# A change to a kernel

A Trainium2 kernel in raw Bass. Each change is traced through the code before it is run; then its result is given, and at the end why.

## The inputs

From the reference program:

~~~python
kernel_name = 'mk_pixart_seq_d2_seqx_r8_73e909'
~~~

The reference program's inputs, by name, type and shape:

~~~text
x: float32 [2, 512, 128]
ctx_1024: float32 [2, 77, 128]
cond_1024: float32 [2, 128]
L0_xcond_ln1_g: float32 [128]
L0_xcond_ln1_b: float32 [128]
L0_xcond_aff1_w: float32 [128, 256]
L0_xcond_aff1_b: float32 [256]
L0_xcond_ln2_g: float32 [128]
L0_xcond_ln2_b: float32 [128]
L0_xcond_aff2_w: float32 [128, 256]
L0_xcond_aff2_b: float32 [256]
L0_xcond_sa_qw: float32 [128, 128]
L0_xcond_sa_qb: float32 [128]
L0_xcond_sa_kw: float32 [128, 128]
L0_xcond_sa_kb: float32 [128]
L0_xcond_sa_vw: float32 [128, 128]
L0_xcond_sa_vb: float32 [128]
L0_xcond_sa_ow: float32 [128, 128]
L0_xcond_sa_ob: float32 [128]
L0_xcond_ca_qw: float32 [128, 128]
L0_xcond_ca_qb: float32 [128]
L0_xcond_ca_kw: float32 [128, 128]
L0_xcond_ca_kb: float32 [128]
L0_xcond_ca_vw: float32 [128, 128]
L0_xcond_ca_vb: float32 [128]
L0_xcond_ca_ow: float32 [128, 128]
L0_xcond_ca_ob: float32 [128]
L0_xcond_ffn_w1: float32 [128, 512]
L0_xcond_ffn_b1: float32 [512]
L0_xcond_ffn_w2: float32 [512, 128]
L0_xcond_ffn_b2: float32 [128]
L1_xcond_ln_gamma: float32 [128]
L1_xcond_ln_beta: float32 [128]
L1_xcond_Wq: float32 [128, 128]
L1_xcond_Wk: float32 [128, 128]
L1_xcond_Wv: float32 [128, 128]
L1_xcond_router_W: float32 [384, 3]
L1_xcond_router_b: float32 [3]
L1_xcond_e_w1: float32 [3, 384, 256]
L1_xcond_e_b1: float32 [3, 256]
L1_xcond_e_w2: float32 [3, 256, 128]
L1_xcond_e_b2: float32 [3, 128]
L1_xcond_gate_w1: float32 [384, 128]
L1_xcond_gate_b1: float32 [128]
L1_xcond_gate_w2: float32 [128, 128]
L1_xcond_gate_b2: float32 [128]
L1_xcond_out_w: float32 [128, 128]
L1_xcond_out_b: float32 [128]
~~~

## The kernel

This version passes the check below. Parts that the changes do not touch are left out, as marked.

~~~python
from contextlib import ExitStack
import concourse.bass as bass
from concourse import mybir
F32 = mybir.dt.float32
BF16 = mybir.dt.bfloat16
ALU = mybir.AluOpType
ACT = mybir.ActivationFunctionType
AX = mybir.AxisListType
B, L, D = 2, 512, 128
H, DH = 16, 8
LC = 77
DFF = 512
P = 128
QT = L // P
E, RH = 3, 256
RC = RH // P
NE = E * RC + 1
NF = DFF // P
EPS = 1e-5
SCALE = 1.0 / (DH ** 0.5)
SCALE1 = D ** -0.5
HEADS = 4
GROUPS = H // HEADS
PARTS = 3
Q_RUNS = [(0, 3), (1, 2), (2, 1)]
K_RUNS = [(None, 3), (None, 2), (None, 1)]
STACK_DMAS = 16 * 3
STRIP_DMAS = 16 * 2
DIRECT_DMAS = 16 * 12
STACK = 6 * DH
STRIP = 64
VECTORS = [("ln1_g", 1), ("ln1_b", 1), ("aff1_b", 2), ("ln2_g", 1), ("ln2_b", 1), ("aff2_b", 2),
           ("sa_qb", 1), ("sa_kb", 1), ("sa_vb", 1), ("sa_ob", 1), ("ca_qb", 1), ("ca_kb", 1),
           ("ca_vb", 1), ("ca_ob", 1), ("ffn_b1", DFF // P), ("ffn_b2", 1), ("ln_gamma", 1),
           ("ln_beta", 1), ("e_b1", E * RC), ("gate_b1", 1), ("gate_b2", 1), ("out_b", 1),
           ("cond", B)]
EARLY = [("vec", sum(n for _, n in VECTORS)), ("aff1_w", 2 * D), ("sa_qw", D), ("sa_kw", D),
         ("sa_vw", D)]
LATE = [("ctxT", B * LC), ("ca_kw", D), ("ca_vw", D), ("Wk", D), ("WqT", D), ("Wv", D),
        ("sa_ow", D), ("ca_qw", D), ("ca_ow", D), ("aff2_w", 2 * D), ("ffn_w1", DFF),
        ("ffn_w2", DFF), ("router_W", 3 * E), ("e_w1", 3 * E * RH), ("e_w2", E * RC * D),
        ("gate_w1", 3 * D), ("gate_w2", D), ("out_w", D)]
def places(fields):
    at, out = 0, {}
    for name, n in fields:
        out[name] = at
        at += n
    return out, at
VEC_AT, _ = places(VECTORS)
EARLY_AT, EARLY_N = places(EARLY)
LATE_AT, LATE_N = places(LATE)
SELF, CROSS = 0, 1
TWO_ONES = 1 + 0x3F80 / 2 ** 23
EVENTS = (4 * QT, 4)
WARM = 8
ROUND = ("M", 0, 1, "M", "V", "M", 2, "M", 3)
WITH_V = ROUND.index("V")
END = len(ROUND) - 1
HIDDEN_RING = (3, 6)
RING = 2 * GROUPS
def plan():
    steps = []
    pairs = [[(kind, b, g) for g in range(2 * r, 2 * r + 2)]
             for kind, b, r in ((SELF, 0, 0), (SELF, 0, 1), (SELF, 1, 0), (CROSS, 0, 0), (CROSS, 0, 1),
                                (SELF, 1, 1), (CROSS, 1, 0), (CROSS, 1, 1))]
    units = [unit for pair in pairs for unit in pair]
    rounds = [(u, kt) for u in units for kt in range(QT if u[0] == SELF else 1)]
    first_round = {u: n for n, (u, kt) in enumerate(rounds) if kt == 0}
    reached = {u for u in units if u[0] == SELF}
    todo = {u: list(range(EVENTS[u[0]])) for u in units}
    due = {}
    def maxima(n=1):
        for _ in range(n):
            ready = sorted((u for u in reached if todo[u]), key=lambda u: (u[0] == SELF, units.index(u)))
            if ready:
                u = ready[0]
                steps.append(("maxima", u, todo[u].pop(0)))
                if not todo[u]:
                    steps.append(("split",) + u)
    def put(n, place, *what):
        due.setdefault((n, place), []).extend(what)
    maxima(EVENTS[SELF])
    steps.append(("mrows",) + units[0])
    for _ in range(WARM):
        maxima()
        steps.append(("warm",))
    for n, (unit, kt) in enumerate(rounds):
        kind, b, g = unit
        if unit == (CROSS, 1, 0):
            due.clear()
            steps += [("values",) + rounds[n - 1] + (n - 1,), ("gather", SELF, 1, 1)]
            steps += [("ffn1", 0, 0), ("natural", SELF, 1, 1), ("normalise", SELF, 1, 1), ("ffn1", 0, 1)]
            steps += [("turn", SELF, 1), ("ffn1", 0, 2), ("project", SELF, 1), ("residual", SELF, 1)]
            steps += [("ffn1", 0, 3), ("queries", 1), ("rests", 1)]
            steps += [("ffn2", 0, c) for c in range(NF)]
            steps += [("norm", 1, 0), ("norm_back", 1, 0), ("context", 0), ("hidden_x", 0, 0)]
            steps += [("context_probs", 0), ("hidden_x", 0, 1), ("context_value", 0)]
            steps += [("hidden_ev", 0, 0), ("router", 0), ("hidden_ev", 0, 1)]
            reached |= {u for u in units if u[:2] == (CROSS, 1)}
            for c in range(2, NE):
                steps += hidden(0, c, c + 1)
                if c == 2:
                    steps += [("router_probs", 0)]
                maxima(EVENTS[CROSS])
                if c >= 3:
                    steps += [("mrows", CROSS, 1, c - 3)]
        if kt == (QT if kind == SELF else 1) - 1 and g % 2 == 1:
            r = g // 2
            put(n + 1, WITH_V + 1, ("gather", kind, b, r))
            put(n + 1, END, ("natural", kind, b, r))
            put(n + 2, 0, ("normalise", kind, b, r))
            if r == 1:
                put(n + 2, WITH_V - 1, ("turn", kind, b))
                put(n + 2, END, ("project", kind, b))
                put(n + 3, 0, ("residual", kind, b))
                if kind == SELF:
                    put(n + 3, 3, ("queries", b))
                    put(n + 3, WITH_V + 1, ("rests", b))
                    put(n + 6, 4, ("reach", b))
                else:
                    put(n + 4, 0, ("norm", 0, b))
                    put(n + 5, END, ("norm_back", 0, b))
        ahead = rounds[n + 2][0] if n + 2 < len(rounds) else unit
        if n + 2 < len(rounds) and rounds[n + 2][1] == 0 and ahead[0] + ahead[1] < 2:
            put(n, WITH_V + 1, ("mrows",) + ahead)
        for place, token in enumerate(ROUND):
            for step in due.pop((n, place), []):
                if step[0] == "reach":
                    reached |= {u for u in units if u[:2] == (CROSS, step[1])}
                else:
                    steps.append(step)
            if token == "M":
                maxima()
            elif token == "V" and n and unit != (CROSS, 1, 0):
                steps.append(("values",) + rounds[n - 1] + (n - 1,))
            elif token == "V":
                if n == 0:
                    steps += [("warm",)] * 2
            else:
                steps.append(("scores", unit, kt, n, token))
                steps.append(("exps", unit, kt, n, token))
    steps += [("values",) + rounds[-1] + (len(rounds) - 1,), ("gather", CROSS, 1, 1), ("spread", 0)]
    steps += [("natural", CROSS, 1, 1), ("normalise", CROSS, 1, 1), ("combine", 0, 0)]
    steps += [("turn", CROSS, 1), ("combine", 0, 1), ("project", CROSS, 1), ("residual", CROSS, 1)]
    steps += [("combine", 0, 2), ("norm", 0, 1)]
    steps += [("combine", 0, c) for c in range(3, E * RC)] + [("norm_back", 0, 1), ("routed", 0)]
    steps += [("ffn1", 1, c) for c in range(NF)] + [("out", 0)]
    steps += [("ffn2", 1, c) for c in range(NF)] + [("norm", 1, 1), ("norm_back", 1, 1)]
    steps += [("context", 1)] + [("hidden_x", 1, c) for c in range(4)]
    steps += [("context_probs", 1), ("hidden_x", 1, 4), ("context_value", 1), ("hidden_x", 1, 5)]
    steps += [("hidden_ev", 1, 0), ("router", 1)] + [("hidden_ev", 1, c) for c in range(1, 4)]
    steps += [("router_probs", 1), ("hidden_ev", 1, 4), ("hidden_ev", 1, 5)] + hidden(1, 6, NE)
    steps += [("spread", 1)] + [("combine", 1, c) for c in range(E * RC)] + [("routed", 1), ("out", 1)]
    return steps
def hidden(b, first, end):
    return [(half, b, c) for c in range(first, end) for half in ("hidden_x", "hidden_ev")]
def counts(steps):
    seen, out = {}, []
    for s in steps:
        k = s[0]
        out.append(seen.get(k, 0))
        seen[k] = out[-1] + 1
    return out
def block_program(nc, x_nat, x_T, early, late, router_b, e_b2, out_T):
    steps = plan()
    nth = counts(steps)
    TURNS = {"mrows": "mT_out", "natural": "o_out", "turn": "oT_out", "project": "x_out",
             "queries": "rest_qx", "norm": "n_normed", "norm_back": "nT_out0"}
    bank_reader, before = [], None
    for st, n in zip(steps, nth):
        turn = st[0] in TURNS and (not st[0].startswith("norm") or st[1:] == (0, 0)) and st[0] != "normalise"
        bank_reader.append((turn, before))
        if turn:
            before = (TURNS[st[0]], n + 1)
    event_at, ev = {}, 0
    for s in steps:
        if s[0] == "maxima":
            event_at[s[1:]] = ev
            ev += 1
    norm_nth = {s[1:]: nth[i] for i, s in enumerate(steps) if s[0] == "norm"}
    fill_nth = {s[1:]: nth[i] for i, s in enumerate(steps) if s[0] == "gather"}
    turn_nth = {s[1:]: nth[i] for i, s in enumerate(steps) if s[0] == "turn"}
    normalise_nth = {s[1:]: nth[i] for i, s in enumerate(steps) if s[0] == "normalise"}
    residual_nth = {s[1:]: nth[i] for i, s in enumerate(steps) if s[0] == "residual"}
    ROUNDS = sum(s[0] == "scores" for s in steps) // HEADS
    CROSS_1 = ROUNDS - GROUPS
    split_nth = {s[1:]: nth[i] for i, s in enumerate(steps) if s[0] == "split"}
    mrows_nth = {s[1:]: nth[i] for i, s in enumerate(steps) if s[0] == "mrows"}
    queries_nth = {s[1]: nth[i] for i, s in enumerate(steps) if s[0] == "queries"}
    with ExitStack() as ctx:
        def sb(name, shape, dt=F32):
            return ctx.enter_context(nc.sbuf_tensor(name, shape, dt))
        def psum(name, shape, dt=F32):
            return ctx.enter_context(nc.psum_tensor(name, shape, dt))
        def sem(name):
            return ctx.enter_context(nc.semaphore(name))
        xn = sb("xn", [P, B * QT, D])
        xT = sb("xT", [P, B, L])
        w_early = sb("w_early", [P, EARLY_N])
        w_late = sb("w_late", [P, LATE_N])
        rb_row = sb("rb_row", [1, E])
        b2_rows = sb("b2_rows", [E, D])
        ident = sb("ident", [P, P])
        ident16 = sb("ident16", [P, P], BF16)
        ones_row = sb("ones_row", [1, P])
        pick = sb("pick", [E, E, P])
        half = sb("half", [P, B * QT])
        stats = sb("stats", [P, B * QT, 6])
        mv = sb("mv", [P, B * QT, 2])
        rstd = sb("rstd", [P, B * QT])
        aff = sb("aff", [P, 2, 2, B])
        lnA = sb("lnA", [P, 2, B])
        lnB = sb("lnB", [P, 2, B])
        normed = sb("normed", [P, B * QT, D])
        xnT = sb("xnT", [P, B, L])
        QS = sb("QS", [P, B, H // 2, L], BF16)
        KS = sb("KS", [P, B, H // 2, L], BF16)
        QX = sb("QX", [P, B, H // 2, L], BF16)
        KX = sb("KX", [P, H // 2, B * LC], BF16)
        part = sb("part", [P, 2, PARTS, L], BF16)
        rest = sb("rest", [P, 2, L])
        partx = sb("partx", [P, PARTS, B * LC], BF16)
        restx = sb("restx", [P, B * LC])
        VS = sb("VS", [P, B * QT, H, 32])
        VX = sb("VX", [LC, B, H, 32])
        PT = sb("PT", [P, 2, HEADS, L])
        negm = sb("negm", [P, RING, QT, 2, 2])
        mrest = sb("mrest", [P, RING, QT, 2, 2])
        mpart = sb("mpart", [P, RING, QT, 2, PARTS, 2], BF16)
        mT = sb("mT", [PARTS * HEADS, 2, L], BF16)
        U = sb("U", [P, 2, L])
        rden = sb("rden", [P, 2, QT, 8])
        O = sb("O", [P, B, QT, D])
        OT = sb("OT", [P, L])
        csa = sb("csa", [P, 2])
        kT1 = sb("kT1", [P, B * LC])
        kfold = sb("kfold", [P, B * LC])
        v1 = sb("v1", [LC, B, D])
        hbias = sb("hbias", [P, E * RC + 1, B])
        rbias = sb("rbias", [P, B, E])
        hT = VS[:, :, :, :].rearrange("p (b a) h c -> p b (a h c)", b=B).rearrange("p b (f t) -> p b f t", t=L)
        s1 = sb("s1", [P, B, QT, LC])
        mx1 = sb("mx1", [P, B, QT])
        sum1 = sb("sum1", [P, B, QT])
        rec1 = sb("rec1", [P, B, QT])
        p1T = sb("p1T", [LC, B, L])
        evT = sb("evT", [P, B, L])
        lg = sb("lg", [P, B, QT, E])
        rmx = sb("rmx", [P, B, QT])
        rsum = sb("rsum", [P, B, QT])
        rrec = sb("rrec", [P, B, QT])
        prT = sb("prT", [E, B, L])
        eh = sb("eh", [P, B, E * RC + 1, L])
        rtT = PT[:, 0, 0:2, :]
        gT = PT[:, 0, 2:4, :]
        dT = PT[:, 1, 0:2, :]
        S = psum("S", [P, 3, 512])
        ST = psum("ST", [P, 3, 512])
        UP = psum("UP", [P, 512])
        MB = psum("MB", [P, 512])
        MB16 = MB[:, :].bitcast(BF16)
        def bank(b, i):
            return [ST[:, 0, :], ST[:, 1, :], ST[:, 2, :], UP[:, :],
                    S[:, 0, :], S[:, 1, :], S[:, 2, :], MB[:, :]][4 * b + i]
        def norm_bank(site, b, i):
            return MB[:, :] if (site, b) == (0, 0) else bank(b, i)
        def hidden_bank(b, c):
            if b == 0:
                return bank(0, c % HIDDEN_RING[0])
            return [bank(0, 2), bank(0, 3), bank(0, 0), bank(0, 1), bank(1, 0), bank(1, 1)][c % HIDDEN_RING[1]]
        scr_q = nc.dram_tensor("scr_q", [B, 6, P, L], BF16, kind="Internal").ap()
        scr_k = nc.dram_tensor("scr_k", [B, 6, P, L], BF16, kind="Internal").ap()
        scr_kx = nc.dram_tensor("scr_kx", [6, P, B * LC], BF16, kind="Internal").ap()
        def ve(name, i=0, n=1):
            at = EARLY_AT["vec"] + VEC_AT[name] + i
            return w_early[:, at:at + n]
        def we(name, i=0, n=D):
            at = EARLY_AT[name] + i * D
            return w_early[:, at:at + n]
        def wl(name, i=0, n=D):
            at = LATE_AT[name] + i * D
            return w_late[:, at:at + n]
        names = """ld_x ld_early ld_xT ld_late ld_small consts ones_set zeros_set
            aff_ready aff_out stats_out rstd_in rstd_out bn_out normed_out normT_ready xnT_out0 xnT_out1
            q_ready k_ready v_ready q1_out k1_out v_out q2_out k2_out rest_q rest_k q3_out k3_out
            stack_q0 stack_q1 stack_k0 stack_k1 stack_kx strips_0 strips_1 strips_qx0 strips_qx1
            ctx_ready ctx_v_ready kx1_out kx_rest kx2_out kx3_out strips_kx vx_out kT1_out v1_out
            mod_step kfold_out small_ready small_out
            s_ready max_out negm_out mp1 mp2 mparts mrows_ready mT_out mrows_in0 mrows_in1
            st_ready exp_out u_ready u_out nat_ready rden_out o_out turn_ready oT_out
            proj_ready x_out qx_ready qx1_out rest_qx qx2_out qx3_out
            n_ready n_stats n_aggr n_var n_rstd n_normed nT_ready nT_out0 nT_out1
            f_ready f_out f2_ready x3_out l_s_ready l_max l_sub l_exp l_sum l_rec l_p l_pT l_pT_out
            l_ev l_ev_out r_ready r_lg r_mx r_sub r_exp r_sum r_rec r_p r_pT r_pT_out
            e_ready e_out pb_ready e_scaled e2_ready rt_out g2_ready g_out d_ready d_out y_out
            stored""".split()
        s = {n: sem(n) for n in names}
        block = ctx.enter_context(nc.Block())
        @block.sync
        def _(sp):
            sp.dma_start(xn[:, :, :], x_nat).then_inc(s["ld_x"], 16)
            sp.dma_start(w_early[:, :], early).then_inc(s["ld_early"], 16)
            sp.dma_start(w_late[:, :], late).then_inc(s["ld_late"], 16)
            sp.dma_start(xT[:, :, :], x_T).then_inc(s["ld_xT"], 16)
            sp.dma_start(rb_row[:, :], router_b).then_inc(s["ld_small"], 16)
            sp.dma_start(b2_rows[:, :], e_b2).then_inc(s["ld_small"], 16)
            def stack(scr, dense, runs, done):
                at = 0
                for first, times in runs:
                    if first is None:
                        src = dense[:, 0:times, :]
                    else:
                        src = dense[:, first:first + 1, :].to_broadcast([P, times, dense.shape[2]])
                    sp.dma_start(scr[at:at + times].rearrange("i p t -> p i t"), src).then_inc(done, 16)
                    at += times
            def strips(dst, scr, done):
                for q in range(2):
                    sp.dma_start(dst[STRIP * q:STRIP * q + STACK].rearrange("p k t -> p (k t)"),
                                 scr[:, 64 * q:64 * q + 64, :].rearrange("i (d k) t -> i d (k t)", d=DH)
                                 ).then_inc(done, 16)
            for b in range(B):
                sp.wait_ge(s["q3_out"], b + 1)
                stack(scr_q[b], part[:, 0, :, :], Q_RUNS, s[f"stack_q{b}"])
                sp.wait_ge(s["k3_out"], b + 1)
                stack(scr_k[b], part[:, 1, :, :], K_RUNS, s[f"stack_k{b}"])
                if b == 0:
                    sp.wait_ge(s["ones_set"], 2)
                sp.wait_ge(s[f"stack_q{b}"], STACK_DMAS)
                strips(QS[:, b, :, :], scr_q[b], s[f"strips_{b}"])
                sp.wait_ge(s[f"stack_k{b}"], STACK_DMAS)
                strips(KS[:, b, :, :], scr_k[b], s[f"strips_{b}"])
                if b == 0:
                    sp.wait_ge(s["kx3_out"], 1)
                    stack(scr_kx, partx[:, :, :], K_RUNS, s["stack_kx"])
            sp.wait_ge(s["stack_kx"], STACK_DMAS)
            strips(KX[:, :, :], scr_kx, s["strips_kx"])
            for i, step in enumerate(steps):
                if step[0] == "mrows":
                    kind, b, g = step[1:]
                    n = nth[i]
                    sp.wait_ge(s["mT_out"], n + 1)
                    dst = QS if kind == SELF else QX
                    for q in range(2):
                        row = STRIP * q + STACK
                        sp.dma_start(dst[row:row + PARTS, b, 2 * g:2 * g + 2, :],
                                     mT[2 * PARTS * q:2 * PARTS * (q + 1), n % 2, :]
                                     ).then_inc(s[f"mrows_in{n % 2}"], 16)
                elif step[0] == "queries":
                    b = step[1]
                    at = 0
                    for i_part, times in Q_RUNS:
                        sp.wait_ge(s[f"qx{i_part + 1}_out"], b + 1)
                        for _ in range(times):
                            for q in range(2):
                                sp.dma_start(QX[STRIP * q + at:STRIP * q + at + DH, b, :, :],
                                             part[64 * q:64 * q + 64, 0, i_part, :]
                                             ).then_inc(s[f"strips_qx{b}"], 16)
                            at += DH
            for b in range(B):
                sp.wait_ge(s["y_out"], b + 1)
                sp.dma_start(out_T[b], dT[:, b, :]).then_inc(s["stored"], 16)
            sp.wait_ge(s["stored"], 16 * B)
        @block.gpsimd
        def _(pool):
            g = nc.gpsimd
            g.memset(ident[:, :], 0.0).then_inc(s["zeros_set"], 1)
            g.memset(ident16[:, :], 0.0).then_inc(s["zeros_set"], 1)
            g.memset(pick[:, :, :], 0.0).then_inc(s["zeros_set"], 1)
            g.memset(half[:, :], -0.5).then_inc(s["zeros_set"], 1)
            g.memset(ones_row[:, :], 1.0).then_inc(s["consts"], 1)
            pool.wait_ge(s["zeros_set"], 4)
            for t in (ident, ident16):
                g.affine_select(out=t[:, :], in_=t[:, :], compare_op=ALU.not_equal, fill=1.0, base=0,
                                pattern=[[-1, P]], channel_multiplier=1).then_inc(s["consts"], 1)
            g.affine_select(out=pick[:, :, :], in_=pick[:, :, :], compare_op=ALU.not_equal, fill=1.0,
                            base=0, pattern=[[-1, E], [0, P]], channel_multiplier=1).then_inc(s["consts"], 1)
            for t in (KS[:, :, :, :], KX[:, :, :]):
                g.memset(t.bitcast(F32), TWO_ONES).then_inc(s["ones_set"], 1)
            pool.wait_ge(s["rstd_in"], 1)
            g.tensor_tensor(rstd[:, :], rstd[:, :], half[:, :], ALU.pow).then_inc(s["rstd_out"], 1)
            g.memset(VS[:, :, :, :], 0.0).then_inc(s["ones_set"], 1)
            g.memset(VX[:, :, :, :], 0.0).then_inc(s["ones_set"], 1)
            pool.wait_ge(s["ones_set"], 4)
            for t, lead in ((VS, B * QT), (VX, B)):
                v = t[:, :, :, :].rearrange("p a (r s j) c -> p (a r) s j c", s=2, j=HEADS)
                for sl in range(2):
                    g.memset(v[:, :, sl, :, 16 * sl + DH], 1.0).then_inc(s["ones_set"], 1)
            for i, step in enumerate(steps):
                if step[0] == "split":
                    n = nth[i]
                    sl = n % RING
                    k, b, grp = step[1:]
                    pool.wait_ge(s["max_out"], event_at[(k, b, grp), EVENTS[k] - 1] + 1)
                    if n >= RING:
                        pool.wait_ge(s["mrows_ready"], n - RING + 1)
                    g.tensor_copy(mpart[:, sl, :, :, 0, :], negm[:, sl, :, :, :]).then_inc(s["mp1"], 1)
                    pool.wait_ge(s["mp1"], 2 * n + 1)
                    g.tensor_tensor(mrest[:, sl, :, :, :], negm[:, sl, :, :, :], mpart[:, sl, :, :, 0, :], ALU.subtract).then_inc(s["mp1"], 1)
                    pool.wait_ge(s["mp1"], 2 * n + 2)
                    g.tensor_copy(mpart[:, sl, :, :, 1, :], mrest[:, sl, :, :, :]).then_inc(s["mp2"], 1)
                    pool.wait_ge(s["mp2"], n + 1)
                    g.tensor_tensor(mpart[:, sl, :, :, 2, :], mrest[:, sl, :, :, :], mpart[:, sl, :, :, 1, :], ALU.subtract).then_inc(s["mparts"], 1)
                elif step[0] == "norm":
                    b = step[2]
                    pool.wait_ge(s["n_var"], nth[i] + 1)
                    g.tensor_tensor(rstd[:, b * QT:(b + 1) * QT], rstd[:, b * QT:(b + 1) * QT],
                                    half[:, b * QT:(b + 1) * QT], ALU.pow).then_inc(s["n_rstd"], 1)
        @block.tensor
        def _(pe):
            mm = nc.tensor.matmul
            pe.wait_ge(s["consts"], 4)
            pe.wait_ge(s["ld_early"], 16)
            cond = ve("cond", 0, B)
            for i in range(2):
                last = mm(MB[:, B * i:B * i + B], we("aff1_w", i), cond, start=True, stop=True)
            last.then_inc(s["aff_ready"], 1)
            for b in range(B):
                for t in range(QT):
                    pe.wait_ge(s["normed_out"], b * QT + t + 1)
                    last = nc.tensor.transpose(ST[:, b, t * P:(t + 1) * P], normed[:, b * QT + t, :], ident[:, :])
                last.then_inc(s["normT_ready"], 1)
            for b in range(B):
                pe.wait_ge(s[f"xnT_out{b}"], 1)
                mm(ST[:, 2 * b, :] if b else S[:, 0, :], we("sa_qw"), xnT[:, b, :], start=True, stop=True).then_inc(s["q_ready"], 1)
                mm(S[:, 1 + b, :], we("sa_kw"), xnT[:, b, :], start=True, stop=True).then_inc(s["k_ready"], 1)
                if b:
                    pe.wait_ge(s["v_out"], 2)
                for t in range(QT):
                    last = mm(UP[:, t * P:(t + 1) * P], xnT[:, b, t * P:(t + 1) * P], we("sa_vw"), start=True, stop=True)
                last.then_inc(s["v_ready"], 1)
            pe.wait_ge(s["ld_late"], 16)
            ctxT = wl("ctxT", 0, B * LC)
            pe.wait_ge(s["aff_out"], 1)
            mm(MB[:, 0:B * LC], wl("ca_kw"), ctxT, start=True, stop=True)
            mm(MB[:, B * LC:2 * B * LC], wl("Wk"), ctxT, start=True, stop=True).then_inc(s["ctx_ready"], 1)
            for b in range(B):
                c = ctxT[:, b * LC:(b + 1) * LC]
                mm(ST[0:LC, 0, b * D:(b + 1) * D], c, wl("ca_vw"), start=True, stop=True)
                last = mm(ST[0:LC, 0, (B + b) * D:(B + b + 1) * D], c, wl("Wv"), start=True, stop=True)
            last.then_inc(s["ctx_v_ready"], 1)
            pe.wait_ge(s["kT1_out"], 1)
            mm(ST[:, 1, 0:B * LC], wl("WqT"), kT1[:, :], start=True, stop=True)
            at = B * LC
            for i in range(2):
                mm(ST[:, 1, at + B * i:at + B * i + B], wl("aff2_w", i), cond, start=True, stop=True)
            at += 2 * B
            mm(ST[:, 1, at:at + 1], wl("sa_ow"), ve("sa_vb"), start=True, stop=True)
            mm(ST[:, 1, at + 1:at + 2], wl("ca_ow"), ve("ca_vb"), start=True, stop=True)
            at += 2
            for c in range(E * RC + 1):
                w = e_w1(wl, c, 2)
                mm(ST[:, 1, at + B * c:at + B * c + B], w, cond, start=True, stop=True)
            at += B * (E * RC + 1)
            pe.wait_ge(s["ld_small"], 32)
            for b in range(B):
                o = ST[:, 1, at + E * b:at + E * b + E]
                mm(o, cond[:, b:b + 1].to_broadcast([P, P]), router_w(w_late, 2), start=True, stop=False)
                last = mm(o, ones_row[:, :], rb_row[:, :], start=False, stop=True)
            last.then_inc(s["small_ready"], 1)
            def maxima(unit, e):
                kind, b, g = unit
                n = event_at[unit, e]
                if n == 0:
                    pe.wait_ge(s["rest_q"], 1)
                    pe.wait_ge(s["rest_k"], 1)
                    pe.wait_ge(s["ones_set"], 8)
                if kind == SELF:
                    pe.wait_ge(s[f"strips_{b}"], 2 * STRIP_DMAS)
                else:
                    pe.wait_ge(s[f"strips_qx{b}"], DIRECT_DMAS)
                    pe.wait_ge(s["strips_kx"], STRIP_DMAS)
                if n == 2:
                    pe.wait_ge(s["rest_k"], B)
                if n >= 3:
                    pe.wait_ge(s["max_out"], n - 2)
                p = e % 2
                r = slice(STRIP * p, STRIP * p + STACK)
                if kind == SELF:
                    i, jj = e // 4, e // 2 % 2
                    last = mm(S[:, n % 3, :], QS[r, b, 2 * g + jj, i * P:(i + 1) * P],
                              KS[r, b, 2 * g + jj, :], start=True, stop=True)
                else:
                    for t in range(2):
                        for jj in range(2):
                            q0 = (2 * (e // 2) + t) * P
                            last = mm(S[:, n % 3, (2 * t + jj) * LC:(2 * t + jj + 1) * LC],
                                      QX[r, b, 2 * g + jj, q0:q0 + P], KX[r, 2 * g + jj, b * LC:(b + 1) * LC],
                                      start=True, stop=True)
                last.then_inc(s["s_ready"], 1)
            def scores(unit, kt, n, j):
                kind, b, g = unit
                if n == 0:
                    pe.wait_ge(s["rest_q"], B)
                    pe.wait_ge(s["small_out"], 1)
                    pe.wait_ge(s["v1_out"], 1)
                m = mrows_nth[unit]
                pe.wait_ge(s[f"mrows_in{m % 2}"], 32 * (m // 2 + 1))
                k = HEADS * n + j
                if k >= 3:
                    pe.wait_ge(s["exp_out"], k - 2)
                if n == CROSS_1:
                    pe.wait_ge(s["e_out"], NE)
                r = slice(STRIP * (j % 2), STRIP * (j % 2) + STACK + PARTS)
                block = 2 * g + j // 2
                if kind == SELF:
                    mm(ST[:, k % 3, :], KS[r, b, block, kt * P:(kt + 1) * P], QS[r, b, block, :],
                       start=True, stop=True).then_inc(s["st_ready"], 1)
                else:
                    mm(ST[0:LC, k % 3, :], KX[r, block, b * LC:(b + 1) * LC], QX[r, b, block, :],
                       start=True, stop=True).then_inc(s["st_ready"], 1)
            def values(unit, kt, n):
                kind, b, g = unit
                nk = QT if kind == SELF else 1
                first = g % 2 == 0 and kt == 0
                final = g % 2 == 1 and kt == nk - 1
                w = fill_nth[kind, b, g // 2]
                if first:
                    if w:
                        pe.wait_ge(s["u_out"], w)
                    else:
                        pe.wait_ge(s["v_out"], 2 * B)
                    if kind == CROSS:
                        pe.wait_ge(s["vx_out"], 2)
                        if b == 1:
                            pe.wait_ge(s["r_pT_out"], 1)
                pe.wait_ge(s["exp_out"], HEADS * (n + 1))
                for j in range(HEADS):
                    h = HEADS * g + j
                    if kind == SELF:
                        last = mm(UP[32 * j:32 * j + 32, :], VS[:, b * QT + kt, h, :], PT[:, n % 2, j, :],
                                  start=first, stop=final)
                    else:
                        last = mm(UP[32 * j:32 * j + 32, :], VX[:, b, h, :], PT[0:LC, n % 2, j, :],
                                  start=first, stop=final)
                last.then_inc(s["u_ready"], 1)
            for i, step in enumerate(steps):
                kind = step[0]
                turn, before = bank_reader[i]
                if turn and before:
                    pe.wait_ge(s[before[0]], before[1])
                elif turn:
                    pe.wait_ge(s["kT1_out"], 1)
                    pe.wait_ge(s["kx_rest"], 1)
                if kind == "maxima":
                    maxima(*step[1:])
                elif kind == "warm":
                    if nth[i] == 0:
                        pe.wait_ge(s["v_out"], 2 * B)
# ... lines 549 to 573 left out
                elif kind == "project":
                    pe.wait_ge(s["oT_out"], nth[i] + 1)
                    mm(MB[:, :], wl("sa_ow" if step[1] == SELF else "ca_ow"), OT[:, :], start=True, stop=True).then_inc(s["proj_ready"], 1)
                elif kind == "queries":
                    b = step[1]
                    pe.wait_ge(s["x_out"], residual_nth[SELF, b] + 1)
                    mm(MB[:, :], wl("ca_qw"), xT[:, b, :], start=True, stop=True).then_inc(s["qx_ready"], 1)
                elif kind == "norm":
                    site, b = step[1:]
                    if site == 0:
                        pe.wait_ge(s["x_out"], residual_nth[CROSS, b] + 1)
                        if b == 1:
                            pe.wait_ge(s["max_out"], len(event_at))
                    else:
                        pe.wait_ge(s["x3_out"], b + 1)
                    for t in range(QT):
                        last = nc.tensor.transpose(norm_bank(site, b, 0)[:, t * P:(t + 1) * P], xT[:, b, t * P:(t + 1) * P], ident[:, :])
                    last.then_inc(s["n_ready"], 1)
                elif kind == "norm_back":
# ... lines 593 to 596 left out
                    last.then_inc(s["nT_ready"], 1)
                elif kind == "ffn1":
                    b, c = step[1:]
                    if c == 0:
# ... lines 601 to 603 left out
                    elif b == 0 and c == 3:
                        pe.wait_ge(s["u_out"], fill_nth[SELF, 1, 1] + 1)
                    mm(bank(b, c), wl("ffn_w1", c), xnT[:, b, :], start=True, stop=True).then_inc(s["f_ready"], 1)
                elif kind == "ffn2":
                    b, c = step[1:]
                    pe.wait_ge(s["f_out"], NF * (b + 1) if c == 0 else NF * b + c + 1)
                    last = mm(bank(b, 3), wl("ffn_w2", c), hT[:, b, c, :], start=(c == 0), stop=(c == NF - 1))
                    if c == NF - 1:
# ... lines 612 to 677 left out
        def _(act):
            a = nc.scalar.activation
            def first_part(ps, bias, dense, out_sem):
                a(dense, ps, ACT.Identity, bias=bias).then_inc(out_sem, 1)
# ... lines 682 to 685 left out
            def values_out(b):
                act.wait_ge(s["v_ready"], b + 1)
                act.wait_ge(s["ones_set"], 8)
                dst = VS[:, b * QT:(b + 1) * QT, :, :].rearrange("p a (r s j) c -> p (a r) s j c", s=2, j=HEADS)
                src = UP[:, :].rearrange("p (ar s j d) -> p ar s j d", s=2, j=HEADS, d=DH)
                for sl in range(2):
                    nc.scalar.copy(dst[:, :, sl, :, 16 * sl:16 * sl + DH], src[:, :, sl, :, :]).then_inc(s["v_out"], 1)
            act.wait_ge(s["q_ready"], 1)
            first_part(S[:, 0, :], ve("sa_qb"), part[:, 0, 0, :], s["q1_out"])
# ... lines 695 to 701 left out
            act.wait_ge(s["ctx_v_ready"], 1)
            dst = VX[:, :, :, :].rearrange("p a (r s j) c -> p (a r) s j c", s=2, j=HEADS)
            src = ST[0:LC, 0, 0:B * D].rearrange("p (ar s j d) -> p ar s j d", s=2, j=HEADS, d=DH)
            for sl in range(2):
                nc.scalar.copy(dst[:, :, sl, :, 16 * sl:16 * sl + DH], src[:, :, sl, :, :]).then_inc(s["vx_out"], 1)
            nc.scalar.copy(v1[:, :, :], ST[0:LC, 0, B * D:2 * B * D].rearrange("p (b d) -> p b d", b=B)).then_inc(s["v1_out"], 1)
            act.wait_ge(s["stack_q0"], STACK_DMAS)
# ... lines 709 to 711 left out
            for i, step in enumerate(steps):
                kind = step[0]
                if kind == "exps":
                    unit, kt, n, j = step[1:]
                    rows = P if unit[0] == SELF else LC
                    if n >= 2 and j == 0:
                        act.wait_ge(s["u_ready"], n - 1)
# ... lines 719 to 734 left out
                elif kind == "turn":
# ... lines 736 to 738 left out
                    nc.scalar.copy(OT[:, :], MB[:, :]).then_inc(s["oT_out"], 1)
                elif kind == "queries":
                    b = step[1]
                    act.wait_ge(s["qx_ready"], b + 1)
                    act.wait_ge(s["strips_qx0"] if b else s["stack_q1"], DIRECT_DMAS if b else STACK_DMAS)
                    first_part(MB[:, :], ve("ca_qb"), part[:, 0, 0, :], s["qx1_out"])
                elif kind == "norm_back":
                    site, b = step[1:]
                    act.wait_ge(s["nT_ready"], norm_nth[site, b] + 1)
                    if site == 0:
                        scale, bias = lnA[:, 1, b:b + 1], lnB[:, 1, b:b + 1]
                    else:
                        scale, bias = ve("ln_gamma"), ve("ln_beta")
                    a(xnT[:, b, :], norm_bank(site, b, 1), ACT.Identity, bias=bias, scale=scale).then_inc(s[f"nT_out{b}"], 1)
                elif kind == "ffn1":
                    b, c = step[1:]
                    act.wait_ge(s["f_ready"], b * NF + c + 1)
# ... lines 756 to 781 left out
        def _(dve):
# ... lines 783 to 801 left out
            def later_parts(ps, bias, dense, rem, n, outs):
                first, r, second, third = [s[x] for x in outs]
                dve.wait_ge(first, n)
                v.scalar_tensor_tensor(rem, ps, bias, dense[:, 0, :], ALU.add, ALU.subtract).then_inc(r, 1)
                dve.wait_ge(r, n)
                v.tensor_copy(dense[:, 1, :], rem).then_inc(second, 1)
                dve.wait_ge(second, n)
                v.tensor_tensor(dense[:, 2, :], rem, dense[:, 1, :], ALU.subtract).then_inc(third, 1)
            Q_OUTS = ("q1_out", "rest_q", "q2_out", "q3_out")
            K_OUTS = ("k1_out", "rest_k", "k2_out", "k3_out")
# ... lines 812 to 831 left out
            for i, step in enumerate(steps):
                kind = step[0]
                if kind == "maxima":
# ... lines 835 to 840 left out
                    dve.wait_ge(s["s_ready"], n + 1)
                    if k == SELF:
                        v.tensor_reduce(negm[:, slot, e // 4, e % 2, e // 2 % 2:e // 2 % 2 + 1], S[:, n % 3, :], AX.X,
                                        ALU.max, negate=True).then_inc(s["max_out"], 1)
                    else:
                        c = 2 * (e // 2)
                        v.tensor_reduce(negm[:, slot, c:c + 2, e % 2, :],
                                        S[:, n % 3, 0:4 * LC].rearrange("p (t jj k) -> p t jj k", t=2, jj=2), AX.X,
                                        ALU.max, negate=True).then_inc(s["max_out"], 1)
                elif kind == "normalise":
# ... lines 851 to 856 left out
                    if k == CROSS and r == 0:
                        dve.wait_ge(s["turn_ready"], turn_nth[SELF, b] + 1)
                    for sl in range(2):
                        o = O[:, b, :, :].rearrange("p t (r s j d) -> p t r s j d", r=2, s=2, j=HEADS)[:, :, r, sl, :, :]
# ... lines 861 to 864 left out
                elif kind == "residual":
# ... lines 866 to 870 left out
                    v.scalar_tensor_tensor(xT[:, b, :], MB[:, :], csa[:, k:k + 1], xT[:, b, :], ALU.add, ALU.add).then_inc(s["x_out"], 1)
                elif kind == "rests":
                    b = step[1]
                    later_parts(MB[:, :], ve("ca_qb"), part[:, 0, :, :], rest[:, 0, :], b + 1,
# ... lines 875 to 952 left out
def e_w1(wl, c, part):
    if c == E * RC:
        return wl("gate_w1", part)
    return wl("e_w1", (part * E + c // RC) * RC + c % RC)
def router_w(w_late, part):
    at = LATE_AT["router_W"] + part * E
    return w_late[:, at:at + E]
def last_round(steps, gather):
    _, kind, b, r = gather
    return max(s[3] for s in steps if s[0] == "values" and s[1] == (kind, b, 2 * r + 1))
def modulation(dve, v, s, aff, lnA, lnB, ps, ve, site, bias, g, bb, out_sem):
    for i in range(2):
        last = v.tensor_scalar(aff[:, site, i, :], ps[:, B * i:B * i + B], ve(bias, i), None, ALU.add)
    last.then_inc(s["mod_step"], 1)
    dve.wait_ge(s["mod_step"], 2 * site + 1)
    v.tensor_scalar(lnA[:, site, :], aff[:, site, 0, :], ve(g), None, ALU.mult)
    v.tensor_scalar(lnB[:, site, :], aff[:, site, 0, :], ve(bb), None, ALU.mult).then_inc(s["mod_step"], 1)
    dve.wait_ge(s["mod_step"], 2 * site + 2)
    v.tensor_tensor(lnB[:, site, :], lnB[:, site, :], aff[:, site, 1, :], ALU.add).then_inc(out_sem, 1)
def kernel(**inputs):
# ... lines 973 to 983 left out
    def wide(w):
        n = w.shape[0] // P
        return w.reshape(n, P, -1).transpose(1, 0, 2).reshape(P, -1)
    vec = np.concatenate([(a["cond_1024"] if n == "cond" else a[n]).reshape(k, P).T for n, k in VECTORS], axis=1)
    late = dict(a, ctxT=a["ctx_1024"].reshape(B * LC, D).T, WqT=a["Wq"].T, ffn_w2=wide(a["ffn_w2"]),
                router_W=wide(a["router_W"]), gate_w1=wide(a["gate_w1"]),
                e_w1=a["e_w1"].reshape(E, 3, P, RH).transpose(2, 1, 0, 3).reshape(P, -1),
                e_w2=wide(a["e_w2"].reshape(E * RH, D)))
    feeds = {
        "x_nat": a["x"].reshape(B * QT, P, D).transpose(1, 0, 2),
        "x_T": a["x"].transpose(2, 0, 1),
        "early": np.concatenate([vec if n == "vec" else a[n] for n, _ in EARLY], axis=1),
        "late": np.concatenate([late[n] for n, _ in LATE], axis=1),
        "router_b": a["router_b"].reshape(1, E),
# ... lines 998 to 1001 left out
    args = [nc.dram_tensor(k, v.shape, mybir.dt.from_np(v.dtype), kind="ExternalInput").ap() for k, v in feeds.items()]
    out = nc.dram_tensor("out_T", (B, D, L), F32, kind="ExternalOutput").ap()
# ... lines 1004 to 1007 left out
~~~

## The check

Each version is built for the chip and then run in the instruction-level simulator with its race detector on. The run must end, and the outputs must be finite and agree with the reference within bounds. A version can fail by a data race, a semaphore race, a deadlock, NaN or inf, wrong values, a read of memory that it has not written, or a refusal by the build. The simulator fills memory that was never written with NaN and refuses most reads of bytes that still belong to an earlier tile. The race detector takes semaphore waits and drains, with what follows from them, as order. Queue order serves between TensorE's matmuls and transposes, except in the row-tile case below; on another engine it does not order a compute instruction's write after an earlier compute instruction's read, whatever the distance. It also counts as data races, when nothing orders them, two engines on one PSUM bank and 32-partition quadrant, reads included; two matmuls from different row tiles of one tiling mode into one bank and quadrant; and two Pool instructions in which different Q7 cores both read or both write the same 16 partitions, the cores being counted from each operand's start partition. A wait on an engine's compute instruction covers its earlier compute instructions. Most reads of SBUF or PSUM bytes last written under another tensor's name are refused, padding included.

## Change 1, to the kernel above

~~~diff
--- before.py
+++ after.py
@@ -115,7 +115,7 @@
                 put(n + 3, 0, ("residual", kind, b))
                 if kind == SELF:
                     put(n + 3, 3, ("queries", b))
-                    put(n + 3, WITH_V + 1, ("rests", b))
+                    put(n + 3, WITH_V + 2, ("rests", b))
                     put(n + 6, 4, ("reach", b))
                 else:
                     put(n + 4, 0, ("norm", 0, b))
@@ -336,16 +336,16 @@
             strips(KX[:, :, :], scr_kx, s["strips_kx"])
             for i, step in enumerate(steps):
                 if step[0] == "mrows":
-                    kind, b, g = step[1:]
+                    k, b, g = step[1:]
                     n = nth[i]
                     sp.wait_ge(s["mT_out"], n + 1)
-                    dst = QS if kind == SELF else QX
+                    dst = QS if k == SELF else QX
                     for q in range(2):
                         row = STRIP * q + STACK
                         sp.dma_start(dst[row:row + PARTS, b, 2 * g:2 * g + 2, :],
                                      mT[2 * PARTS * q:2 * PARTS * (q + 1), n % 2, :]
                                      ).then_inc(s[f"mrows_in{n % 2}"], 16)
-                elif step[0] == "queries":
+                elif step[0] == "rests":
                     b = step[1]
                     at = 0
                     for i_part, times in Q_RUNS:
~~~

### Trace

1. The hunks, in order.
 - `plan()`: `("rests", b)` moves from place `WITH_V + 1` to `WITH_V + 2` of round n+3. It touches MB, `part[:, 0]`, `rest`, and `rest_qx`, `qx2_out`, `qx3_out`.
 - SP, mrows branch: local `kind` becomes `k`; same `dst`, same `mrows_in0/1`.
 - SP: the direct copies into QX now go with the "rests" step, not "queries"; `strips_qx{b}` counts are the same.

2. The rename: `k, b, g = step[1:]`, then `dst = QS if k == SELF else QX`. Nothing else in the SP loop uses `kind`, so rows, slots and increments are unaltered.

3. The SP hunk: ("rests", b) carries b in `step[1]`, as ("queries", b) does. Each b has one of each, so six issues × two q = 12 DMAs, and 12 × 16 = `DIRECT_DMAS`. The waits `qx{i_part + 1}_out >= b + 1` are retained. Only the place relative to mrows copies on SP could move. For b = 1 the explicit list puts `("queries", 1), ("rests", 1)` side by side, so nothing lies between.

4. Where does the plan hunk land? ROUND has "M" at 0, 3, 5, 7 and "V" at 4, so WITH_V = 4. Due steps are emitted before their token. The old place 5 comes before the third "M"; the new place 6 comes after that "M" and before score 2.

5. The rounds: SELF 0 has four groups × four kt, rounds 0–15. SELF 1 groups 0 and 1 are rounds 16–19 and 20–23. CROSS 0 is 24–27, SELF 1 groups 2 and 3 are 28–35, CROSS 1 is 36–39. The pair (SELF, 0, 1) ends at n = 15, which gives queries 0 at (18, 3) and rests 0 now at (18, 6). For SELF 1, n = 35, and `due.clear()` at round 36 drops the puts in favour of the explicit list.

6. Does any other step now lie between queries 0 and rests 0? In round 18, `rounds[20]` is ((SELF, 1, 1), 0): kt is 0 and kind + b = 1 < 2. So `put(n, WITH_V + 1, ("mrows",) + ahead)` puts mrows at (18, 5). Previously rests, put in round 15, stood ahead of it in the same list. Now the order is: queries 0, M, V, mrows (SELF, 1, 1), M, rests 0, score 2.

7. What does mrows wait for on PE? TURNS holds both "mrows" and "queries": `"queries": "rest_qx"`. After queries 0, `before = (TURNS[st[0]], n + 1)` is ("rest_qx", 1). Maxima and values are not turns, so mrows receives it, and PE executes `pe.wait_ge(s[before[0]], before[1])`, that is rest_qx >= 1, before its own work and before every later PE instruction.

8. Who raises rest_qx? `later_parts` on DVE, in the "rests" branch, through `.then_inc(r, 1)`; the argument tuple is partly left out, but the TURNS entry and the Q_OUTS pattern fit. What stands before it on DVE? The "M" of place 5, if it emits one. Events before round 18: 16 + 8 warm + 18 × 4 = 96. Round 18 gives 96 at place 0, 97 at place 3, 98 at place 5. SELF units have 8 × 16 = 128 events and all are in `reached` from the start, so event 98 exists.

9. DVE at event 98 executes `dve.wait_ge(s["s_ready"], n + 1)`, so s_ready >= 99. The 99th increment is the matmul of event 98 on PE, which follows mrows. PE stands at rest_qx >= 1 with s_ready at most 98. DVE cannot reach rests. Could ACT break this? ACT gives `qx1_out` in its queries step, which satisfies one wait of rests, but raises neither rest_qx nor s_ready in the printed lines. The cycle holds whichever engine copies mT; those copy lines are left out.

10. Remaining: SP would wait at mrows for `mT_out`, also behind PE, so it only joins the stall. QX consumers in CROSS 0 still wait `strips_qx0 >= DIRECT_DMAS`; they are never reached.

11. Weighing: the rename and the SP move are harmless by themselves. The moved rests step closes a loop in round 18: PE mrows waits for rest_qx from DVE, and DVE maxima 98 waits for s_ready from PE. Both waits are fixed by program order on their queues, so every schedule meets it, before any output is stored. The forecast is a deadlock.

Verdict before the run: it deadlocks (chance of passing: 2 in 100).

### Result

The version deadlocked.

~~~text
DeadlockException: Deadlock detected!
simulate(): machine quiescent with 25 timeline(s) still parked — deadlock:
  core 0 I-1109: parked on SemWait { wait: SyncWait { sync_type: semaphore, id: 176, ant_name: Some("rest_qx"), wait_mode: sem_ge_imm, wait_value: Some(1), wait_reg: None }, receive_overhead_ns: 12 }
  core 0 I-110: parked on SemWait { wait: SyncWait { sync_type: semaphore, id: 160, ant_name: Some("mT_out"), wait_mode: sem_ge_imm, wait_value: Some(6), wait_reg: None }, receive_overhead_ns: 0 }
  core 0 I-2376: parked on SemWait { wait: SyncWait { sync_type: semaphore, id: 159, ant_name: Some("mrows_ready"), wait_mode: sem_ge_imm, wait_value: Some(6), wait_reg: None }, receive_overhead_ns: 4 }
  core 0 I-254: parked on SemWait { wait: SyncWait { sync_type: semaphore, id: 154, ant_name: Some("max_out"), wait_mode: sem_ge_imm, wait_value: Some(114), wait_reg: None }, receive_overhead_ns: 35 }
[cut]
~~~

## Trying a fix

Steps 6 to 9 found this. The message's `rest_qx` at 1 is PE's wait before mrows (SELF, 1, 1); `mT_out` at 6 is SP's wait for that same sixth mrows. A repair must put this mrows behind rests; moving it too keeps the change's later rests.

~~~diff
--- before.py
+++ after.py
@@ -123,5 +123,5 @@
         ahead = rounds[n + 2][0] if n + 2 < len(rounds) else unit
         if n + 2 < len(rounds) and rounds[n + 2][1] == 0 and ahead[0] + ahead[1] < 2:
-            put(n, WITH_V + 1, ("mrows",) + ahead)
+            put(n, WITH_V + 2, ("mrows",) + ahead)
         for place, token in enumerate(ROUND):
             for step in due.pop((n, place), []):
~~~

In round 18 rests, put in round 15, precedes mrows in the list of place 6, so event 98, then rests, then mrows can run. SP keeps its order of QX copies before the mrows copies. Every moved mrows has one more maxima step before it, stays after its round's gather, and still comes over a round before its first score. The risk lies in left-out waits on `mrows_ready` and the mT slots; the spacing between mrows steps is unchanged. Chance of passing: 88 in 100.

The patched version passed the check.

The run confirms that the deadlock is gone and that no new race or wrong value shows under the check; it was not run on a chip. The patch cures the fault, keeping every hunk. It gives eleven mrows steps the later place though only round 18's needed it; by the printed lines a move in that round alone should do (not run). "Every moved mrows has one more maxima step before it" is false: in round 30 all 144 reached events are already spent, so ten of the eleven have one more and that round's order of steps is unchanged. "the spacing between mrows steps is unchanged" does not hold throughout: the first mrows and those of CROSS 1 keep their places. "A repair must put this mrows behind rests" is too strict: by the printed waits, mrows ahead of queries 0 in round 18 would not wait for `rest_qx` either (not run).

## Why change 1 failed

The rule comes from the code: each engine meets its waits in program order, and a turn on MB waits for the reader of the turn before it. The reader's engine must therefore reach its step without work that stands behind that wait. Before the change rests, put in round 15, headed the list of place 5 to which round 18 appended mrows, so DVE reached rests without needing anything behind PE's wait at mrows. A chip would hang as well (not run).

The trace in hindsight. The forecast was right, and steps 6 to 9 decided it. The runs bear them out: with mrows behind rests the version ends. The printed part of the message shows PE's half of the cycle; DVE's wait on `s_ready` is not in it and rests on the code. The message supports step 10 on SP as well. Step 8 took the left-out argument tuple of rests from TURNS, and the result agrees with that. Step 9 left open who copies mT; the printed message does not name the engine, and the patched version does not settle it either.

To carry over. When a step moves within a scheduled plan, list what now stands between it and the step that hands over the shared bank, and check on each engine whether a wait there needs the moved step while that step's own engine waits for work behind it.
